# A change to a kernel

A Trainium2 kernel in raw Bass. Each change is traced through the code before it is run; then its result is given, and at the end why.

## The inputs

The reference program's inputs, by name, type and shape:

~~~text
x: float32 [3125, 256]
src: int32 [100000]
dst: int32 [100000]
L0_gnn_w_in: float32 [256, 256]
L0_gnn_b_in: float32 [256]
L0_gnn_ln1_g: float32 [2, 256]
L0_gnn_ln1_b: float32 [2, 256]
L0_gnn_ln2_g: float32 [2, 256]
L0_gnn_ln2_b: float32 [2, 256]
L0_gnn_wq: float32 [2, 256, 256]
L0_gnn_bq: float32 [2, 256]
L0_gnn_wk: float32 [2, 256, 256]
L0_gnn_bk: float32 [2, 256]
L0_gnn_wv: float32 [2, 256, 256]
L0_gnn_bv: float32 [2, 256]
L0_gnn_wo: float32 [2, 256, 256]
L0_gnn_bo: float32 [2, 256]
L0_gnn_w1: float32 [2, 256, 1024]
L0_gnn_b1: float32 [2, 1024]
L0_gnn_w2: float32 [2, 1024, 256]
L0_gnn_b2: float32 [2, 256]
L0_ffn_Wr: float32 [256, 8]
L0_ffn_br: float32 [8]
L0_ffn_W1: float32 [8, 256, 512]
L0_ffn_b1: float32 [8, 512]
L0_ffn_W2: float32 [8, 512, 256]
L0_ffn_b2: float32 [8, 256]
L0_ffn_gamma: float32 [256]
L0_ffn_beta: float32 [256]
~~~

## The kernel

This version passes the check below. Parts that the changes do not touch are left out, as marked.

~~~python
from contextlib import ExitStack
import concourse.bass as bass
from concourse import mybir
ALU = mybir.AluOpType
ACT = mybir.ActivationFunctionType
AX = mybir.AxisListType
F32 = mybir.dt.float32
BF16 = mybir.dt.bfloat16
I32 = mybir.dt.int32
U32 = mybir.dt.uint32
N, D, E = 3125, 256, 100000
H, DH = 8, 32
LAYERS, FFN = 2, 1024
NEXP, FE, TOPK = 8, 512, 2
EPS = 1e-5
CAPACITY = float(-(-(N * 125) // (NEXP * 100)))
P = 128
TN = 125
NT = N // TN
BT = 5
NBATCH = NT // BT
# ... lines 22 to 26 left out
NGRP = -(-NB // G)
# ... lines 28 to 38 left out
ROW = 2 * D
OWN = D - 2 * H
WOFF = D - H
MC = ROW - OWN
QC = D + H
QT = 26
RING = SLOTS * QD * ROW
# ... lines 46 to 52 left out
def hold(eng, sem, value, passed):
    eng.wait_ge(sem, value)
    eng.sem_inc(passed, 1)
# ... lines 56 to 58 left out
    def did(self, ins):
        ins.then_inc(self.sem, 1)
        self.n += 1
        return self.n
    def sync(self, eng, n=None):
        eng.wait_ge(self.sem, self.base + (self.n if n is None else n))
PASSES = {
    "in": ["norm", "turn", "proj", "norm", "turn", "qkv"],
    "mid": ["agg", "turn", "proj", "norm", "turn", "mlp", "norm", "turn", "qkv"],
    "last": ["agg", "turn", "proj", "norm", "turn", "mlp", "norm"],
    "moe": ["take", "turn", "mlp", "norm"],
}
def count(kind, *names):
    return sum(s in names for s in PASSES[kind])
# ... lines 73 to 79 stand in the diff
def program(nc, A, out):
    ctx = ExitStack()
    with ctx, nc.allow_non_contiguous_dma(reason="index tables and columns of vectors, once"):
        def sb(name, shape, dt=F32):
            return ctx.enter_context(nc.sbuf_tensor(name, shape, dt))
        def sem(name):
            return ctx.enter_context(nc.semaphore(name))
# ... lines 87 to 92 left out
        kv_table = scratch("kv_table", [N, ROW])
        kv_table2 = scratch("kv_table2", [N, ROW])
# ... lines 95 to 123 left out
        g_col = sb("g_col", [P, 4, 2])
# ... lines 125 to 129 left out
        ones = sb("ones", [P, P])
        half = sb("half", [P, BT])
        small = sb("small", [P, 64])
        stat = sb("stat", [TN, BT, 6])
# ... lines 134 to 137 left out
        def part(n, p=P):
            nonlocal o
            v = ring[0:p, o:o + n]
            o += n
            return v
        kv_b = part(BT * ROW, TN).rearrange("p (j c) -> p j c", j=BT)
        tok = part(BT * D, TN).rearrange("p (j c) -> p j c", j=BT)
        tok_T = part(2 * BT * TN).rearrange("p (a n) -> p a n", a=2)
        x_in = part(BT * D, TN).rearrange("p (j c) -> p j c", j=BT)
# ... lines 147 to 153 stand in the diff
        qr = part(BT * QC, TN).rearrange("p (j c) -> p j c", j=BT)
        o = at_tokens
        tokens = part(NT * D, TN).rearrange("p (t c) -> p t c", t=NT)
        at_late = o
        own_v = part(BT * D, TN).rearrange("p (j c) -> p j c", j=BT)
        home = part(BT * MC, TN).rearrange("p (j c) -> p j c", j=BT)
        w_up = part(2 * FFN).rearrange("p (a n) -> p a n", a=2)
        w_down = part(FFN // P * D).rearrange("p (f n) -> p f n", f=FFN // P)
        at_up = o
        up_T = part(FFN // P * BT * TN).rearrange("p (f n) -> p f n", f=FFN // P)
        at_rest = o
        assert o <= RING
        h_spare = kv_b.rearrange("p j c -> p (j c)")[:, 0:BT * D].rearrange("p (j c) -> p j c", j=BT)
        h_n = {"mid": x_in, "last": h_spare, "moe": h_spare}
        o = at_up
        l_max = part(4 * NB, H).rearrange("p (a b) -> p a b", a=4)
        l_ge = part(4 * H, HB).rearrange("p (a e h) -> p a e h", a=2, e=2)
        assert o <= at_rest
        o = at_rest
        l_first = part(2 * MC, HB).rearrange("p (a c) -> p a c", a=2)
        l_home = part(2 * MC, HB).rearrange("p (a c) -> p a c", a=2)
        l_same = part(2 * NB, HB).rearrange("p (a b) -> p a b", a=2)
        assert o <= RING
        o = at_late
        e_hot = part(NT * NB // 2, TN).bitcast(BF16).rearrange("p (t b) -> p t b", t=NT)
        e_step = part(NT * P // 2, TN).bitcast(BF16).rearrange("p (t b) -> p t b", t=NT)
        e_quads = part(NB * 2 * QD).bitcast(I32)
        e_rix = part(NB).bitcast(U32)
        e_iota = part(NB)
        e_cnt, e_c127, e_c0, e_base, e_nv1, e_first, e_cont, e_one, e_pass, e_t0, e_t1 = (part(NB) for _ in range(11))
# ... lines 184 to 222 left out
        bank = [ctx.enter_context(nc.psum_tensor(f"bank{i}", [P, 512], F32)) for i in range(8)]
# ... lines 224 to 227 left out
        S = {n: sem(n) for n in (
            "sp_passed", "pool_passed", "dve_passed", "act_passed", "pe_passed", "pool_const", "dst_in", "src_in", "ends_in", "pads", "zeroed", "prep", "prep_pe", "cuts_made", "ql_out", "quads_out",
            "rows_ix", "rows_in", "hots", "slot_ix", "quads_in", "pens_made", "pens_out", "pad_out",
            "w_in_dma", "w_pe", "w_dve", "w_step", "kv_out", "h_out", "q_out", "q_in", "out_done", "pass_over", "edges_over",
            "pens_in", "spread", "near", "hot_q", "q_ready", "q_used", "self_copied", "score",
            "chain", "lanes", "ends_kept", "weights", "z_sum", "w_ready", "wpos_near", "wpos", "agg", "evac", "agg_out0", "agg_out1", "agg_out2", "agg_out3", "ix_staged", "home_ix",
            "l_pe", "l_dve", "l_act", "l_in", "l_home", "l_put",
            "route", "route_dma", "route_pe", "route_act", "chosen")}
        gath = [sem(f"gath{s}") for s in range(SLOTS)]
        ONLY = {"x_late": ("last",), "home": ("mid", "last"), "kvc": ("in", "mid"), "up": ("mid", "last", "moe"), "gelu": ("mid", "last", "moe")}
        PS = {k: {n: sem(f"{n}_{k}") for n in (
            "x_in", "x_late", "out_free", "head", "stat", "rs_ready", "rs_step", "dve", "tok", "turned", "evac", "mm", "bank_free", "up", "gelu", "kvc", "done", "home")
            if k in ONLY.get(n, PASSES)} for k in PASSES}
        W_TOTAL = {"in": 10, "mid": 26, "last": 34}
        PASS_NO = {"in": 0, "mid": 1, "last": 2, "moe": 3}
        b2_rows = x_in[:, 0:TOPK, :]
        MLP_CUT = ((0, 3 * TN), (3 * TN, 2 * TN))
        def batches(eng, kind, one, between=None):
            if kind == "in":
                for it in range(NBATCH):
                    one(it, it == NBATCH - 1)
                    if between:
                        between(it)
            else:
                with eng.Fori(0, NBATCH - 1) as it:
                    one(it, False)
                one(NBATCH - 1, True)
# ... lines 255 to 263 left out
        vec, ten, sca, gps, syn = nc.vector, nc.tensor, nc.scalar, nc.gpsimd, nc.sync
        @block.sync
        def _(sp):
            sp.dma_start(o_dst, A["dst"].rearrange("(p c) -> p c", p=TN)).then_inc(S["dst_in"], 16)
            ends_of = A["dst"][0:FULLB * EBLK].rearrange("(b e) -> b e", e=EBLK)
# ... lines 269 to 271 left out
            sp.dma_start(o_src, A["src"].rearrange("(p c) -> p c", p=TN)).then_inc(S["src_in"], 16)
            def load_w(kind, layer):
                todo = []
                if kind == "in":
                    todo += [(w_sq[:, :, :], A["L0_gnn_w_in"].rearrange("(a p) n -> p a n", p=P)),
                             (bias_sq[:, :], A["L0_gnn_b_in"].rearrange("(a n) -> a n", a=1).to_broadcast([TN, D]))]
                else:
                    todo += [(w_sq[:, :, :], A["L0_gnn_wo"][layer].rearrange("(a p) n -> p a n", p=P)),
                             (bias_sq[:, :], A["L0_gnn_bo"][layer:layer + 1, :].to_broadcast([TN, D])),
                             (w_up[:, :, :], A["L0_gnn_w1"][layer].rearrange("(a p) n -> p a n", p=P)),
                             (up_bias[:, :], A["L0_gnn_b1"][layer].rearrange("(f p) -> p f", p=P)),
                             (w_down[:, :, :], A["L0_gnn_w2"][layer].rearrange("(f p) n -> p f n", p=P)),
                             (bias_down[:, :], A["L0_gnn_b2"][layer:layer + 1, :].to_broadcast([TN, D])),
                             (g_col[:, 2, :], A["L0_gnn_ln2_g"][layer].rearrange("(a p) -> p a", p=P)),
                             (g_col[:, 3, :], A["L0_gnn_ln2_b"][layer].rearrange("(a p) -> p a", p=P))]
                if kind in ("in", "mid"):
# ... lines 288 to 294 stand in the diff
                    sp.dma_start(o_, i_).then_inc(S["w_in_dma"], 16)
            def q_tiles(at, n):
                sp.dma_start(qs[:, bass.ds(at * QC, n * QC)].rearrange("p (t c) -> p t c", c=QC),
                             q_tab.rearrange("(t p) c -> p t c", p=P)[:, bass.ds(at, n), :]).then_inc(S["q_in"], 16)
            def dense(kind):
                s, no = PS[kind], PASS_NO[kind]
                n_tok, n_used = count(kind, "turn") * BT, count(kind, "proj", "mlp") * BT
                def rows(t, it, c0=0, c1=None):
                    return t.rearrange("(t p) c -> p t c", p=TN)[:, bass.ds(it * BT, BT), c0:c1]
                def load_x(it):
                    sp.dma_start(x_in[:, :, :], rows(A["x"], it)).then_inc(s["x_late" if kind == "last" else "x_in"], 16)
                def load_h(it):
                    sp.dma_start(h_n[kind][:, :, :], rows(h_dram, it)).then_inc(s["x_in"], 16)
                def load_v(it):
                    sp.dma_start(own_v[:, :, :], rows(kv_in, it, D, ROW)).then_inc(s["x_in"], 16)
                def batch(it, last):
                    if not last:
                        if kind == "in":
                            hold(sp, s["tok"], it * n_tok + BT, S["sp_passed"])
                            load_x(it + 1)
                        if kind in ("mid", "last"):
                            hold(sp, s["tok"], it * n_tok + BT, S["sp_passed"])
                            load_v(it + 1)
                            hold(sp, s["bank_free"], it * n_used + BT + 3, S["sp_passed"])
                            load_h(it + 1)
                        if kind == "last":
                            hold(sp, s["stat"], it * (2 * BT) + 2 * BT, S["sp_passed"])
                            load_x(it + 1)
                    if kind in ("in", "mid"):
                        for j in range(BT):
                            hold(sp, s["kvc"], it * BT + j + 1, S["sp_passed"])
                            sp.dma_start(kv_out.rearrange("(t p) c -> p t c", p=TN)[:, bass.ds(it * BT + j, 1), :],
                                         kv_b[:, j:j + 1, :]).then_inc(S["kv_out"], 16)
# ... lines 328 to 333 left out
                    else:
                        sp.dma_start(rows(h_dram, it), h_b[:, :, :]).then_inc(S["h_out"], 16)
                        if kind in ("in", "mid"):
                            sp.dma_start(rows(q_tab[0:N, :], it), qf).then_inc(S["q_out"], 16)
# ... lines 338 to 343 left out
                def between(it):
# ... lines 345 to 349 left out
                    if it == 1:
# ... lines 351 to 355 left out
                        for b in range(G):
                            n = len(range(b, NB, G))
                            rows_of = pens_d[b:b + (n - 1) * G + 1:G, :].rearrange("(a g) e -> a g e", a=1)
                            sp.dma_start(pens[LANES + b * H:LANES + (b + 1) * H, 0:n * P].rearrange("p (g e) -> p g e", e=P),
                                         rows_of.to_broadcast([H, n, P])).then_inc(S["pens_in"], 16)
# ... lines 361 to 363 left out
                sp.sem_inc(s["out_free"], 1)
# ... lines 365 to 387 left out
            def edges(layer):
                def put(b, i):
                    hold(sp, S["evac"], b + layer * NB + 1, S["sp_passed"])
# ... lines 391 to 403 left out
            load_w("mid", 0)
# ... lines 405 to 410 left out
            dense("mid")
            kv_in = kv_table2
            edges(1)
            sp.wait_ge(S["edges_over"], 2)
            load_w("last", 1)
            firsts(1)
            dense("last")
# ... lines 418 to 426 stand in the diff
                ex = sp.value_load(exp_ix[0:1, i:i + 1], min_val=0, max_val=NEXP - 1)
                sp.dma_start(w_up[:, :, i * FE:(i + 1) * FE], A["L0_ffn_W1"].rearrange("x (a p) n -> p (x a) n", p=P)[:, bass.ds(ex * 2, 2), :]).then_inc(r, 16)
                sp.dma_start(up_bias[:, i * f:(i + 1) * f], A["L0_ffn_b1"].rearrange("x (f p) -> p (x f)", p=P)[:, bass.ds(ex * f, f)]).then_inc(r, 16)
                sp.dma_start(w_down[:, i * f:(i + 1) * f, :], A["L0_ffn_W2"].rearrange("x (f p) n -> p (x f) n", p=P)[:, bass.ds(ex * f, f), :]).then_inc(r, 16)
                sp.dma_start(b2_rows[:, i, :], A["L0_ffn_b2"][bass.ds(ex, 1), :].to_broadcast([TN, D])).then_inc(r, 16)
            dense("moe")
        @block.gpsimd
        def _(pool):
# ... lines 435 to 452 left out
            def quad_rows(b0, b1):
                for b in range(b0, b1):
                    gps.indirect_dma_start(out=e_quads[:, b * 2 * QD:(b + 1) * 2 * QD], out_offset=None, in_=quads,
                                           in_offset=bass.IndirectOffsetOnAxis(ap=e_rix[:, b:b + 1], axis=0)).then_inc(S["quads_in"], 16)
            def dense(kind):
                s, n_norm = PS[kind], count(kind, "norm")
                def homes(it):
                    gps.tensor_copy(stage_h[:, :], home_ix[:, bass.ds(it * BT, BT)]).then_inc(S["ix_staged"], 1)
                    hold(pool, S["ix_staged"], it + {"mid": NGRP + 1, "last": 2 * NGRP + NBATCH + 1}[kind], S["pool_passed"])
                    for j in range(BT):
                        gps.indirect_dma_start(out=home[:, j, :], out_offset=None, in_=agg_d[0:NB * P, :],
                                               in_offset=bass.IndirectOffsetOnAxis(ap=stage_h[:, j:j + 1], axis=0)).then_inc(s["home"], 16)
                def batch(it, last):
# ... lines 466 to 468 left out
                    for k in range(n_norm):
                        hold(pool, s["stat"], it * (n_norm * BT) + (k + 1) * BT, S["pool_passed"])
                        gps.tensor_scalar(rs[:, :], mv[:, :, 1], EPS, 1.0, ALU.add, ALU.mult).then_inc(s["rs_step"], 1)
                        hold(pool, s["rs_step"], it * n_norm + k + 1, S["pool_passed"])
                        gps.tensor_tensor(rs[:, :], rs[:, :], half[0:TN, :], ALU.pow).then_inc(s["rs_ready"], 1)
# ... lines 474 to 516 left out
            pool.wait_ge(S["h_out"], NBATCH * 16)
            pool.wait_ge(S["q_out"], NBATCH * 16)
# ... lines 519 to 525 left out
            pool.wait_ge(S["h_out"], 2 * NBATCH * 16)
            pool.wait_ge(S["q_out"], 2 * NBATCH * 16)
# ... lines 528 to 533 left out
        def _(pe):
            pe.wait_ge(S["prep"], PREP_LESS)
            for t in range(NT):
                for a in range(2):
                    mm = ten.matmul(bank[3][0:TN, 480 + t:481 + t], n_less[:, a, t * TN:(t + 1) * TN], ones_b[0:LB, 0:1], start=(a == 0), stop=(a == 1))
            mm.then_inc(S["prep_pe"], 1)
            def slots_of_cuts():
                for t in range(NT):
                    pe.wait_ge(S["hots"], 2 * t + 2)
                    mm = ten.matmul(bank[2][:, 0:NB], e_step[:, t, :], e_hot[:, t, :], start=(t == 0), stop=(t == NT - 1))
                mm.then_inc(S["prep_pe"], 1)
                pe.wait_ge(S["prep"], PREP_CNT)
                ten.matmul(bank[3][:, 0:NB], row127, e_cnt, start=True, stop=True).then_inc(S["prep_pe"], 1)
                ten.matmul(bank[3][:, NB:2 * NB], row0, e_cnt, start=True, stop=True).then_inc(S["prep_pe"], 1)
                ten.matmul(bank[2][:, NB:2 * NB], shift, e_cnt, start=True, stop=True).then_inc(S["prep_pe"], 1)
                pe.wait_ge(S["prep"], PREP_SPREAD)
                for a in range(2):
                    mm = ten.transpose(bank[2][0:HB, a * P:(a + 1) * P], e_cnt[:, a * HB:(a + 1) * HB], ident[:, :])
                mm.then_inc(S["prep_pe"], 1)
                pe.wait_ge(S["prep"], PREP_ROWS)
                for n, x in enumerate((contn_row, e_t0, e_t1)):
                    for a in range(2):
                        mm = ten.transpose(bank[3][0:HB, (n * 2 + a) * H:(n * 2 + a + 1) * H], x[0:H, a * HB:(a + 1) * HB], ident[0:H, 0:H])
                for a in range(2):
                    mm = ten.transpose(bank[2][0:HB, a * P:(a + 1) * P], e_nrel[:, a * HB:(a + 1) * HB], ident[:, :])
                mm.then_inc(S["prep_pe"], 1)
            def fold(kind):
                pe.wait_ge(S["w_in_dma"], 16 * W_TOTAL[kind])
                mm = None
# ... lines 563 to 569 stand in the diff
                            mm = ten.matmul(bank[6][:, f:f + 1], w_up[:, a, f * P:(f + 1) * P], g_col[:, 3, a:a + 1], start=(a == 0), stop=(a == 1))
                mm.then_inc(S["w_pe"], 1)
            def dense(kind, between=None):
                s = PS[kind]
                n_turn, n_mm = count(kind, "turn") * BT, count(kind, "proj", "mlp", "qkv") * BT
                n_used = count(kind, "proj", "mlp") * BT
                n_mlp = FFN // P * 2
                FREE = [2, 3, 3, 4, 5]
                def batch(it, last):
                    turn = used = kvc = 0
                    for stage in PASSES[kind]:
                        if stage == "turn":
                            for j in range(BT):
                                pe.wait_ge(s["tok"], it * n_turn + turn + j + 1)
                                if j >= 2:
                                    pe.wait_ge(s["evac"], it * n_turn + turn + j - 1)
                                for a in range(2):
                                    mm = ten.transpose(bank[j % 2][:, a * TN:(a + 1) * TN], tok[:, j, a * P:(a + 1) * P], ident[0:TN, 0:TN])
                                mm.then_inc(s["turned"], 1)
                            turn += BT
                        elif stage == "proj":
                            for j in range(BT):
                                pe.wait_ge(s["evac"], it * n_turn + turn - BT + j + 1)
                                pe.wait_ge(s["bank_free"], it * n_used + used + FREE[j])
                                o_ = bank[4 + j % 3][0:TN, 0:D]
                                for a in range(2):
                                    mm = ten.matmul(o_, tok_T[:, a, j * TN:(j + 1) * TN], w_sq[:, a, :], start=(a == 0), stop=(a == 1))
                                mm.then_inc(s["mm"], 1)
                            used += BT
                        elif stage == "mlp":
                            pe.wait_ge(s["evac"], it * n_turn + turn)
                            for n in range(n_mlp):
                                f, (c0, cn) = n // 2, MLP_CUT[n % 2]
                                if n >= 4:
                                    pe.wait_ge(s["gelu"], it * n_mlp + n - 3)
                                for a in range(2):
                                    mm = ten.matmul(bank[n % 4][:, 0:cn], w_up[:, a, f * P:(f + 1) * P], tok_T[:, a, c0:c0 + cn], start=(a == 0), stop=(a == 1))
                                mm.then_inc(s["up"], 1)
                            pe.wait_ge(s["gelu"], it * n_mlp + n_mlp)
                            for j in range(BT):
                                pe.wait_ge(s["bank_free"], it * n_used + used + FREE[j])
                                o_ = bank[4 + j % 3][0:TN, 0:D]
                                for f in range(FFN // P):
                                    mm = ten.matmul(o_, up_T[:, f, j * TN:(j + 1) * TN], w_down[:, f, :], start=(f == 0), stop=(f == FFN // P - 1))
                                mm.then_inc(s["mm"], 1)
                            used += BT
                        elif stage == "qkv":
                            for j in range(BT):
                                pe.wait_ge(s["evac"], it * n_turn + turn - BT + j + 1)
# ... lines 619 to 627 stand in the diff
                g0, b0 = layer * NGRP, layer * NB
                def spread(k, i, n, fresh=False):
                    if not fresh:
                        hold(pe, S["near"], n * 2, S["pe_passed"])
                    ten.matmul(b_hot, ident_b[0:G, i:i + 1].to_broadcast([G, P]),
                               pens[0:G, bass.ds(k * P, P)], start=True, stop=True).then_inc(S["spread"], 1)
                def queries(i, n, t, fresh=False):
# ... lines 635 to 637 left out
                    for a in range(2):
                        mm = ten.matmul(b_q[i % 2][:, 0:QC], hot_q[:, i % 4, a * P:(a + 1) * P], qs[:, bass.ds(t * QC + a * QC, QC)],
                                        start=(a == 0), stop=(a == 1))
                    mm.then_inc(S["q_ready"], 1)
                def sums(par, i, n, fresh=False):
# ... lines 643 to 645 left out
                    if not fresh:
                        pe.wait_ge(S["evac"], n - 1)
                    for j in range(QD):
                        lo = OWN if j == 0 else D
                        mm = ten.matmul(b_acc[i % 2][:, lo - OWN:MC], hot_w[:, i % 4, :], chunk[:, s, j, lo:ROW], start=(j == 0), stop=(j == QD - 1), skip_group_check=True)
                    mm.then_inc(S["agg"], 1)
                def maxima(k, nk, n):
                    hold(pe, S["chain"], (k + g0) * CHAIN + (2 if n == 1 else 5), S["pe_passed"])
                    if n == 1:
                        mm = ten.transpose(b_ch[0:nk * H, 0:P], top[:, 0:nk * H], ident[:, :])
                    else:
                        mm = ten.transpose(b_ch[:, P:P + nk * H], m_lane[0:nk * H, :], ident[0:nk * H, 0:nk * H])
# ... lines 658 to 664 left out
                def step(k, par, tk, tn, first, nk, nn):
                    if nn:
                        t = tiles_of((k + 1) * G + 2, G if nn == G else nn - 2)
                    if not nn:
                        pe.wait_ge(S["near"], (b0 + NB) * 2)
# ... lines 670 to 683 left out
                pe.wait_ge(S["q_in"], (layer + 1) * (NBATCH + 1) * 16)
# ... lines 685 to 699 left out
            def links(layer):
# ... lines 701 to 711 left out
                for a in range(2):
                    for c in range(2):
                        mm = ten.matmul(bank[2 + a][0:HB, 0:MC], l_same[:, c, a * HB:(a + 1) * HB], l_first[:, c, :], start=(c == 0), stop=(c == 1))
# ... lines 715 to 724 left out
            fold("mid")
            pe.wait_ge(S["w_dve"], 2)
            dense("mid")
# ... lines 728 to 730 left out
            fold("last")
            pe.wait_ge(S["w_dve"], 3)
            dense("last")
            pe.wait_ge(S["pass_over"], 3)
            for a in range(2):
                for t in range(NT):
                    mm = ten.matmul(bank[0][:, a:a + 1], tokens[:, t, a * P:(a + 1) * P], ones[0:TN, 0:1], start=(t == 0), stop=(t == NT - 1))
            mm.then_inc(S["route_pe"], 1)
            pe.wait_ge(S["route_dma"], 64)
            pe.wait_ge(S["route"], R_MEAN)
# ... lines 741 to 747 stand in the diff
            dense("moe")
        @block.scalar
        def _(act):
            def dense(kind):
                s = PS[kind]
                n_turn, n_mm = count(kind, "turn") * BT, count(kind, "proj", "mlp", "qkv") * BT
                n_mlp = FFN // P * 2
                def batch(it, last):
                    turn = mm = 0
                    for stage in PASSES[kind]:
                        if stage == "turn":
                            for j in range(BT):
                                act.wait_ge(s["turned"], it * n_turn + turn + j + 1)
                                sca.activation(tok_T[:, :, j * TN:(j + 1) * TN], bank[j % 2][:, 0:2 * TN].rearrange("p (a n) -> p a n", a=2), ACT.Copy).then_inc(s["evac"], 1)
                            turn += BT
                        elif stage == "mlp":
                            for n in range(n_mlp):
# ... lines 765 to 781 stand in the diff
            def edges(layer):
                g0, b0 = layer * NGRP, layer * NB
                def node_near(i, n, fresh=False):
                    if not fresh:
                        hold(act, S["q_ready"], n - 3, S["act_passed"])
                    act.wait_ge(S["spread"], n + 1)
                    for a in range(2):
                        sca.activation(hot_q[:, i % 4, a * P:(a + 1) * P], b_hot, ACT.Abs, bias=row_of[:, a:a + 1]).then_inc(S["near"], 1)
                def node_hot(i, n):
                    act.wait_ge(S["near"], n * 2 + 2)
                    sca.activation(hot_q[:, i % 4, :], hot_q[:, i % 4, :], ACT.Relu, bias=ones[:, 0:1], scale=-1.0).then_inc(S["hot_q"], 1)
                def copy_self(par, i, n):
                    act.wait_ge(S["q_ready"], n + 1)
                    sca.activation(s5[:, par, i, :, QD], b_q[i % 2][:, D:QC], ACT.Copy).then_inc(S["self_copied"], 1)
                def place(b, i, n, fresh=False):
                    if not fresh:
                        hold(act, S["agg"], n - 3, S["act_passed"])
                    sca.activation(hot_w[:, i % 4, :], iota_f[:, 0:P], ACT.Abs, bias=nwpos[:, bass.ds(b, 1)]).then_inc(S["wpos_near"], 1)
                    act.wait_ge(S["wpos_near"], n + 1)
                    sca.activation(hot_w[:, i % 4, :], hot_w[:, i % 4, :], ACT.Relu, bias=ones[:, 0:1], scale=-1.0).then_inc(S["wpos"], 1)
                def evacuate(k, i, n, fresh=False):
                    if not fresh:
                        hold(act, S[f"agg_out{i % 4}"], k * (G // 4 * 16) + (layer * (NB // 4) + i // 4) * 16, S["act_passed"])
                    act.wait_ge(S["agg"], n + 1)
                    sca.activation(stage_o[:, i % 4, :], b_acc[i % 2][:, 0:MC], ACT.Copy).then_inc(S["evac"], 1)
                def ahead(k1, par1, i, nn, fresh=False):
                    n = k1 * G + (b0 + i)
# ... lines 809 to 813 left out
                def step(k, par, tk, tn, first, nk, nn):
# ... lines 815 to 819 left out
                    sca.activation(mtab[0:nk * H, :, bass.ds(k, 1)], m_lane[0:nk * H, ::P - 1].rearrange("p (e a) -> p e a", a=1), ACT.Copy).then_inc(S["ends_kept"], 1)
                    sca.activation(pen_now[:, :], pens[LANES:P, bass.ds((k + 1) * P if nn else 0, P + 1)], ACT.Copy).then_inc(S["ends_kept"], 1)
# ... lines 822 to 825 left out
                    sca.activation(w_of[par][:, 0:nk], s5[:, par, 0:nk, :, 0:QD].rearrange("p b h j -> p b j h"), ACT.Exp).then_inc(S["weights"], 1)
                    sca.activation(mine[:, :, 0, OWN:WOFF], s5[:, par, 0:nk, :, QD], ACT.Exp).then_inc(S["weights"], 1)
# ... lines 828 to 851 left out
            def links(layer):
                act.wait_ge(S["l_dve"], layer * L_DVE + L_ARG)
                sca.activation(l_max[:, 2:4, :], l_max[:, 2:4, :], ACT.Exp).then_inc(S["l_act"], 1)
# ... lines 855 to 861 left out
            for n, (at, i_, w, b_) in enumerate(((R_E1, 8, NEXP, 58), (R_E2, 16, NEXP, 58), (R_E3, 60, TOPK, 58))):
                act.wait_ge(S["route"], at)
                sca.activation(small[0:1, i_:i_ + w], small[0:1, i_:i_ + w], ACT.Exp, bias=small[0:1, b_:b_ + 1]).then_inc(S["route_act"], 1)
            dense("moe")
        @block.vector
        def _(v):
            tt, ts = vec.tensor_tensor, vec.tensor_scalar
            st = Steps(S["prep"])
            def do(ins):
                st.did(ins)
                st.sync(v)
# ... lines 873 to 904 left out
            def slots_of_cuts():
# ... lines 906 to 983 left out
                v.sem_inc(S["pens_made"], 1)
            def homes_of_nodes():
                do(tt(e_big.rearrange("p (t b) -> p t b", t=NT), e_hot, e_base[0:TN, :].rearrange("p (a b) -> p a b", a=1).to_broadcast([TN, NT, NB]), ALU.mult))
# ... lines 987 to 990 left out
                v.sem_inc(S["home_ix"], 1)
            def edges_of_slots():
# ... lines 993 to 997 left out
                do(vec.scalar_tensor_tensor(out=e_v, in0=e_v, scalar=1.0, in1=e_nv1.rearrange("p (b a) -> p b a", a=1).to_broadcast([P, NB, QD]), op0=ALU.add, op1=ALU.is_equal))
# ... lines 999 to 1002 left out
            def between(it):
                if it == 0:
                    slots_of_cuts()
                elif it == 1:
                    homes_of_nodes()
                elif it == NBATCH - 1:
                    edges_of_slots()
                    v.wait_ge(S["pens_in"], 2 * G * 16)
                    do(vec.tensor_copy(pen_now[:, :], pens[LANES:P, 0:P + 1]))
            def fold(kind):
                w = S["w_step"]
                n0 = {"in": 0, "mid": W_STEPS["in"], "last": W_STEPS["in"] + W_STEPS["mid"]}[kind]
                ws = Steps(w, n0)
# ... lines 1016 to 1023 stand in the diff
                    ws.sync(v)
                    ws.did(ts(row_qkv[:, 0:D], row_qkv[:, 0:D], sc, None, ALU.mult))
                if kind in ("mid", "last"):
                    ws.did(tt(up_bias[:, :], up_bias[:, :], bank[6][:, 0:FFN // P], ALU.add))
                    for a in range(2):
                        ws.did(ts(w_up[:, a, :], w_up[:, a, :], g_col[:, 2, a:a + 1], None, ALU.mult))
                ws.sync(v)
                assert ws.n == W_STEPS[kind], ws.n
                v.sem_inc(S["w_dve"], 1)
            def dense(kind, between=None):
                s = PS[kind]
                n_tok, n_mm = count(kind, "turn") * BT, count(kind, "proj", "mlp", "qkv") * BT
                n_used = count(kind, "proj", "mlp") * BT
                n_norm = count(kind, "norm")
                n_x = {"in": 16, "mid": 32, "last": 32, "moe": 16}[kind]
                def tokens_of(it):
                    return tokens[:, bass.ds(it * BT, BT), :]
                def norm(it, no, src, dst, ready, st, begun=False):
                    if not begun:
                        for j in range(BT):
                            st.did(vec.bn_stats(stat[:, j, :], src[:, j, :]))
                    hold(v, st.sem, st.base + st.n, S["dve_passed"])
                    for j in range(BT):
                        vec.bn_aggr(mv[:, j, :], stat[:, j, :]).then_inc(s["stat"], 1)
                    v.wait_ge(s["stat"], it * (n_norm * BT) + (no + 1) * BT)
                    v.wait_ge(s["rs_ready"], it * n_norm + no + 1)
# ... lines 1050 to 1057 left out
                def head(it):
                    st = Steps(s["head"], it * H_STEPS[kind])
                    if kind != "moe":
                        v.wait_ge(s["x_in"], it * n_x + n_x)
                    if kind in ("mid", "last"):
                        v.wait_ge(s["home"], it * (BT * 16) + BT * 16)
                    if kind == "in":
                        norm(it, 0, x_in, tok, s["tok"], st)
                    elif kind == "moe":
                        for j in range(BT):
                            vec.tensor_copy(tok[:, j, :], tokens[:, bass.ds(it * BT + j, 1), :].rearrange("p a c -> p (a c)")).then_inc(s["tok"], 1)
                        v.wait_ge(s["tok"], it * n_tok + BT)
                        st.did(bias(tokens_of(it), bias_down))
                    else:
# ... lines 1072 to 1080 left out
                        for j in range(BT):
                            tt(tok[:, j, :].rearrange("p (h d) -> p d h", h=H), own_v[:, j, :].rearrange("p (d h) -> p d h", h=H),
                               den[:, j:j + 1, :].to_broadcast([TN, DH, H]), ALU.mult).then_inc(s["tok"], 1)
                        st.did(bias(h_n[kind], bias_sq))
                    assert st.n == H_STEPS[kind], (kind, st.n)
                def batch(it, last):
# ... lines 1087 to 1089 left out
                    tiles = tokens_of(it) if kind in ("last", "moe") else None
                    stages = PASSES[kind][1:]
                    def next_head():
                        if not last:
                            v.wait_ge(s["evac"], it * n_tok + n_tok)
                            head(it + 1)
                    v.wait_ge(s["out_free"], it + 1)
                    if kind == "moe":
                        next_head()
                    for k, stage in enumerate(stages):
                        if stage in ("proj", "mlp"):
                            if k == 1 and kind != "in":
                                v.wait_ge(s["head"], it * H_STEPS[kind] + H_STEPS[kind])
                            x = tiles if kind == "moe" else h_b
# ... lines 1104 to 1108 left out
                            for j in range(BT):
                                v.wait_ge(s["mm"], it * n_mm + mm + j + 1)
# ... lines 1111 to 1113 left out
                                elif kind == "moe":
                                    ins = tt(tiles[:, j, :], tiles[:, j, :], r, ALU.add)
                                elif stage == "proj":
# ... lines 1117 to 1119 left out
                                ins.then_inc(s["bank_free"], 1)
# ... lines 1121 to 1125 left out
                            hold(v, s["bank_free"], it * n_used + used + 3, S["dve_passed"])
                        elif stage == "norm":
                            feeds = k + 1 < len(stages)
                            src = tiles if kind == "moe" else h_b
                            dst = tok if feeds else h_b if kind == "moe" else tiles
                            norm(it, norms, src, dst, s["tok"] if feeds else None, st, begun=True)
                            norms += 1
                            if feeds:
                                turns += 1
                                if "mlp" in stages[k:]:
                                    v.wait_ge(s["tok"], it * n_tok + turns * BT)
                                    st.did(bias(h_b, bias_down)); st.sync(v)
                                    if kind == "last":
                                        v.wait_ge(s["x_late"], it * 16 + 16)
                                        st.did(tt(h_b[:, :, :], h_b[:, :, :], x_in[:, :, :], ALU.add)); st.sync(v)
                                if turns == n_tok // BT:
                                    next_head()
# ... lines 1143 to 1150 stand in the diff
                    if kind == "moe":
                        v.wait_ge(s["x_in"], it * n_x + n_x)
                        gain, shift = bank[7][0:TN, 0:D], bank[7][0:TN, D:2 * D]
                        for x, op in ((gain, ALU.mult), (shift, ALU.add)):
                            for j in range(BT):
                                st.did(tt(h_b[:, j, :], h_b[:, j, :], x, op))
                            st.sync(v)
                        st.did(tt(h_b[:, :, :], h_b[:, :, :], h_n[kind][:, :, :], ALU.add)); st.sync(v)
                    assert st.n == D_STEPS[kind], (kind, st.n)
                    v.sem_inc(s["done"], 1)
                v.sem_inc(s["bank_free"], 3)
                head(0)
                batches(v, kind, batch, between)
                v.sem_inc(S["pass_over"], 1)
            def edges(layer):
                g0, b0 = layer * NGRP, layer * NB
                def scores(par, i, turn, n):
                    s = par * G + i
                    v.wait_ge(gath[s], turn * (QD * 16) + (layer * uses(s) + 1) * QD * 16)
                    v.wait_ge(S["self_copied"], n + 1)
                    k_ = chunk[:, s, :, 0:D]
                    q = b_q[i % 2][:, 0:D].rearrange("p (a w) -> p a w", a=1).to_broadcast([P, QD, D])
# ... lines 1173 to 1177 left out
                def weigh(par, i):
                    val = chunk[:, par * G + i, :, D:ROW].rearrange("p j (d h) -> p j d h", h=H)
                    w = w_of[par][:, i].rearrange("p j (a h) -> p j a h", a=1).to_broadcast([P, QD, DH, H])
                    tt(val, val, w, ALU.mult).then_inc(S["w_ready"], 1)
                def step(k, par, tk, tn, first, nk, nn):
                    n = k * G + b0
# ... lines 1184 to 1187 left out
                    ch.did(tt(s[:, :, :, 0:QD], s[:, :, :, 0:QD], pen[:, :, 0:QD].rearrange("p b (a j) -> p b a j", a=1).to_broadcast([P, nk, H, QD]), ALU.add))
# ... lines 1189 to 1193 left out
                    ch.did(tt(s[:, :, :, QD], s[:, :, :, QD], pen[:, :, QD:QD + 1].to_broadcast([P, nk, H]), ALU.add))
# ... lines 1195 to 1223 left out
                v.wait_ge(S["evac"], (layer + 1) * NB)
                v.sem_inc(S["edges_over"], 1)
            def links(layer):
# ... lines 1227 to 1249 left out
                for e, x in enumerate((l_first, l_home)):
# ... lines 1251 to 1253 left out
                    ls.did(tt(x, x, l_ge[:, :, e, :].rearrange("p a (c h) -> p a c h", c=1).to_broadcast([HB, 2, MC // H, H]), ALU.mult))
# ... lines 1255 to 1265 left out
            fold("mid")
            dense("mid")
            edges(1)
            links(1)
            fold("last")
            dense("last")
            st = Steps(S["route"])
            def col(c, n=NEXP):
                return small[0:1, c:c + n]
            def softmax_top(x, e_no, n=NEXP):
                do(vec.tensor_reduce(col(58, 1), col(x, n), AX.X, ALU.max))
                do(ts(col(58, 1), col(58, 1), -1.0, None, ALU.mult))
                assert st.n == (R_E1, R_E2, R_E3)[e_no], (e_no, st.n)
                v.wait_ge(S["route_act"], e_no + 1)
                do(vec.tensor_reduce(col(59, 1), col(x, n), AX.X, ALU.add))
                do(vec.reciprocal(col(59, 1), col(59, 1)))
            v.wait_ge(S["route_pe"], 1)
# ... lines 1283 to 1289 stand in the diff
            do(ts(col(24), col(16), CAPACITY, None, ALU.is_gt))
            do(ts(col(16), col(16), CAPACITY, None, ALU.max))
            do(vec.reciprocal(col(16), col(16)))
            do(ts(col(16), col(16), CAPACITY, -1.0, ALU.mult, ALU.add))
            do(tt(col(16), col(16), col(24), ALU.mult))
            do(ts(col(16), col(16), 1.0, None, ALU.add))
            do(tt(col(16), col(16), col(8), ALU.mult))
            softmax_top(16, 1)
            do(ts(col(16), col(16), col(59, 1), None, ALU.mult))
            for i in range(TOPK):
                do(vec.tensor_reduce(col(60 + i, 1), col(16), AX.X, ALU.max))
                do(ts(col(24), col(16), col(60 + i, 1), None, ALU.is_equal))
                do(ts(col(32), col(24), -99.0, 99.0, ALU.mult, ALU.add))
                do(tt(col(24), col(24), iota_f[0:1, 0:NEXP], ALU.mult))
                do(tt(col(32), col(32), col(24), ALU.add))
                do(vec.tensor_reduce(col(40 + i, 1), col(32), AX.X, ALU.min))
                do(ts(col(24), iota_f[0:1, 0:NEXP], col(40 + i, 1), -10.0, ALU.is_equal, ALU.mult))
                do(tt(col(16), col(16), col(24), ALU.add))
            vec.tensor_copy(exp_ix[:, :], col(40, TOPK)).then_inc(S["chosen"], 1)
            softmax_top(60, 2, TOPK)
            do(ts(col(62, TOPK), col(60, TOPK), col(59, 1), None, ALU.mult))
            assert st.n == R_TOPW, st.n
            v.wait_ge(S["route_pe"], 4)
# ... lines 1313 to 1339 left out
~~~

## The check

Each version is built for the chip and then run in the instruction-level simulator with its race detector on. The run must end, and the outputs must be finite and agree with the reference within bounds. A version can fail by a data race, a semaphore race, a deadlock, NaN or inf, wrong values, a read of memory that it has not written, or a refusal by the build. The simulator fills memory that was never written with NaN and refuses most reads of bytes that still belong to an earlier tile.

## Change 1, to the kernel above

~~~diff
--- before.py
+++ after.py
@@ -73,7 +73,7 @@
 R_MEAN, R_E1, R_E2, R_E3, R_TOPW, R_WEIGHTS = 1, 4, 17, 38, 41, 46
 W_STEPS = {"in": 7, "mid": 10, "last": 3}
 H_STEPS = {"in": 5, "mid": 6, "last": 6, "moe": 1}
-D_STEPS = {"in": 15, "mid": 21, "last": 17, "moe": 21}
+D_STEPS = {"in": 25, "mid": 31, "last": 17, "moe": 21}
 PREP_LESS, PREP_CNT, PREP_SPREAD, PREP_ROWS = 6, 27, 31, 93
 L_ARG, L_ON, L_FIRST, L_DVE = 8, 9, 11, 14
 QUADS_AT = (12, 64, 116, 168, NB)
@@ -147,7 +147,7 @@
         h_b = part(BT * D, TN).rearrange("p (j c) -> p j c", j=BT)
         w_qkv = part(2 * 3 * D).rearrange("p (a n) -> p a n", a=2)
         w_sq = part(2 * D).rearrange("p (a n) -> p a n", a=2)
-        row_qkv = part(3 * D, 1)
+        row_qkv = part(3 * D, TN)
         bias_sq, bias_down = part(D, TN), part(D, TN)
         at_tokens = o
         qf = part(BT * QC, TN).rearrange("p (j c) -> p j c", j=BT)
@@ -288,7 +288,7 @@
                     nl = 0 if kind == "in" else layer + 1
                     for i, n in enumerate("qkv"):
                         todo += [(w_qkv[:, :, i * D:(i + 1) * D], A[f"L0_gnn_w{n}"][nl].rearrange("(a p) n -> p a n", p=P)),
-                                 (row_qkv[:, i * D:(i + 1) * D], A[f"L0_gnn_b{n}"][nl:nl + 1, :])]
+                                 (row_qkv[:, i * D:(i + 1) * D], A[f"L0_gnn_b{n}"][nl:nl + 1, :].to_broadcast([TN, D]))]
                     todo += [(g_col[:, 0, :], A["L0_gnn_ln1_g"][nl].rearrange("(a p) -> p a", p=P)),
                              (g_col[:, 1, :], A["L0_gnn_ln1_b"][nl].rearrange("(a p) -> p a", p=P))]
                 for o_, i_ in todo:
@@ -418,9 +418,9 @@
             sp.wait_ge(S["pass_over"], 3)
             r = S["route_dma"]
             sp.dma_start(w_qkv[:, 0, 0:2 * NEXP].rearrange("p (a n) -> p a n", a=2), A["L0_ffn_Wr"].rearrange("(a p) n -> p a n", p=P)).then_inc(r, 16)
-            sp.dma_start(row_qkv[:, 0:NEXP], A["L0_ffn_br"].rearrange("(a n) -> a n", a=1)).then_inc(r, 16)
-            sp.dma_start(row_qkv[:, D:2 * D], A["L0_ffn_gamma"].rearrange("(a n) -> a n", a=1)).then_inc(r, 16)
-            sp.dma_start(row_qkv[:, 2 * D:3 * D], A["L0_ffn_beta"].rearrange("(a n) -> a n", a=1)).then_inc(r, 16)
+            sp.dma_start(row_qkv[0:1, 0:NEXP], A["L0_ffn_br"].rearrange("(a n) -> a n", a=1)).then_inc(r, 16)
+            sp.dma_start(row_qkv[0:1, D:2 * D], A["L0_ffn_gamma"].rearrange("(a n) -> a n", a=1)).then_inc(r, 16)
+            sp.dma_start(row_qkv[0:1, 2 * D:3 * D], A["L0_ffn_beta"].rearrange("(a n) -> a n", a=1)).then_inc(r, 16)
             sp.wait_ge(S["chosen"], 1)
             f = FE // P
             for i in range(TOPK):
@@ -563,7 +563,7 @@
                 if kind in ("in", "mid"):
                     for c0, c1, b in ((0, 512, bank[4]), (512, 768, bank[5])):
                         for a in range(2):
-                            mm = ten.matmul(b[0:1, 0:c1 - c0], g_col[:, 1, a:a + 1], w_qkv[:, a, c0:c1], start=(a == 0), stop=(a == 1))
+                            mm = ten.matmul(b[0:TN, 0:c1 - c0], g_col[:, 1, a:a + 1].to_broadcast([P, TN]), w_qkv[:, a, c0:c1], start=(a == 0), stop=(a == 1))
                 if kind in ("mid", "last"):
                     for f in range(FFN // P):
                         for a in range(2):
@@ -619,9 +619,8 @@
                                 if j >= 2:
                                     pe.wait_ge(s["kvc"], it * BT + j - 1)
                                 for c0, c1, b in ((0, 512, bank[4 + 2 * (j % 2)]), (512, 768, bank[5 + 2 * (j % 2)])):
-                                    ten.matmul(b[0:TN, 0:c1 - c0], ones[0:1, 0:TN], row_qkv[:, c0:c1], start=True, stop=False)
                                     for a in range(2):
-                                        mm = ten.matmul(b[0:TN, 0:c1 - c0], tok_T[:, a, j * TN:(j + 1) * TN], w_qkv[:, a, c0:c1], start=False, stop=(a == 1))
+                                        mm = ten.matmul(b[0:TN, 0:c1 - c0], tok_T[:, a, j * TN:(j + 1) * TN], w_qkv[:, a, c0:c1], start=(a == 0), stop=(a == 1))
                                 mm.then_inc(s["mm"], 1)
                 batches(pe, kind, batch, between)
             def edges(layer):
@@ -741,7 +740,7 @@
             for a in range(2):
                 mm = ten.matmul(bank[1][0:1, 0:NEXP], small[:, a:a + 1], w_qkv[:, 0, a * NEXP:(a + 1) * NEXP], start=(a == 0), stop=(a == 1))
             mm.then_inc(S["route_pe"], 1)
-            ten.matmul(bank[7][0:TN, :], ones[0:1, 0:TN], row_qkv[:, D:3 * D], start=True, stop=True).then_inc(S["route_pe"], 1)
+            ten.matmul(bank[7][0:TN, :], ones[0:1, 0:TN], row_qkv[0:1, D:3 * D], start=True, stop=True).then_inc(S["route_pe"], 1)
             pe.wait_ge(S["route"], R_TOPW)
             ten.matmul(bank[2][:, 0:TOPK], ones[0:1, :], small[0:1, 62:64], start=True, stop=True).then_inc(S["route_pe"], 1)
             pe.wait_ge(S["route"], R_WEIGHTS)
@@ -765,17 +764,6 @@
                                 f, (c0, cn) = n // 2, MLP_CUT[n % 2]
                                 act.wait_ge(s["up"], it * n_mlp + n + 1)
                                 sca.activation(up_T[:, f, c0:c0 + cn], bank[n % 4][:, 0:cn], ACT.Gelu, bias=up_bias[:, f:f + 1]).then_inc(s["gelu"], 1)
-                        elif stage == "qkv":
-                            act.wait_ge(s["out_free"], it + 1)
-                            if kind == "mid" or it:
-                                act.wait_ge(S["q_out"], it * 16 + PASS_NO[kind] * NBATCH * 16)
-                            for j in range(BT):
-                                act.wait_ge(s["mm"], it * n_mm + mm + j + 1)
-                                b0, b1 = bank[4 + 2 * (j % 2)], bank[5 + 2 * (j % 2)]
-                                sca.activation(qf[:, j, 0:D], b0[0:TN, 0:D], ACT.Copy)
-                                sca.activation(kv_b[:, j, 0:D], b0[0:TN, D:2 * D], ACT.Copy)
-                                sca.activation(kv_b[:, j, D:ROW].rearrange("p (d h) -> p h d", h=H),
-                                               b1[0:TN, 0:D].rearrange("p (h d) -> p h d", h=H), ACT.Copy).then_inc(s["kvc"], 1)
                         if stage in ("proj", "mlp"):
                             mm += BT
                 batches(act, kind, batch)
@@ -1016,8 +1004,8 @@
                 v.wait_ge(S["w_pe"], PASS_NO[kind] + 1)
                 sc = DH ** -0.5
                 if kind in ("in", "mid"):
-                    ws.did(tt(row_qkv[:, 0:512], row_qkv[:, 0:512], bank[4][0:1, 0:512], ALU.add))
-                    ws.did(tt(row_qkv[:, 512:768], row_qkv[:, 512:768], bank[5][0:1, 0:256], ALU.add))
+                    ws.did(tt(row_qkv[:, 0:512], row_qkv[:, 0:512], bank[4][0:TN, 0:512], ALU.add))
+                    ws.did(tt(row_qkv[:, 512:768], row_qkv[:, 512:768], bank[5][0:TN, 0:256], ALU.add))
                     for a in range(2):
                         ws.did(ts(w_qkv[:, a, 0:D], w_qkv[:, a, 0:D], g_col[:, 0, a:a + 1], sc, ALU.mult, ALU.mult))
                         ws.did(ts(w_qkv[:, a, D:3 * D], w_qkv[:, a, D:3 * D], g_col[:, 0, a:a + 1], None, ALU.mult))
@@ -1143,8 +1131,16 @@
                             else:
                                 st.sync(v)
                         elif stage == "qkv":
+                            if kind == "mid" or it:
+                                v.wait_ge(S["q_out"], it * 16 + PASS_NO[kind] * NBATCH * 16)
                             for j in range(BT):
-                                v.wait_ge(s["kvc"], it * BT + j + 1)
+                                v.wait_ge(s["mm"], it * n_mm + mm + j + 1)
+                                b0, b1 = bank[4 + 2 * (j % 2)][0:TN], bank[5 + 2 * (j % 2)][0:TN]
+                                st.did(tt(qf[:, j, 0:D], b0[:, 0:D], row_qkv[:, 0:D], ALU.add))
+                                st.did(tt(kv_b[:, j, 0:D], b0[:, D:2 * D], row_qkv[:, D:2 * D], ALU.add))
+                                tt(kv_b[:, j, D:ROW].rearrange("p (d h) -> p h d", h=H), b1[:, 0:D].rearrange("p (h d) -> p h d", h=H),
+                                   row_qkv[:, 2 * D:3 * D].rearrange("p (h d) -> p h d", h=H), ALU.add).then_inc(s["kvc"], 1)
+                                st.sync(v)
                                 st.did(tt(qr[:, j, 0:D], qf[:, j, 0:D], kv_b[:, j, 0:D], ALU.mult)); st.sync(v)
                                 st.did(vec.tensor_reduce(qf[:, j, D:QC], qr[:, j, 0:D].rearrange("p (h d) -> p h d", h=H), AX.X, ALU.add))
                             st.sync(v)
@@ -1283,7 +1279,7 @@
             do(ts(small[:, 0:2], bank[0][:, 0:2], 1.0 / N, None, ALU.mult))
             assert st.n == R_MEAN
             v.wait_ge(S["route_pe"], 2)
-            do(tt(col(8), bank[1][0:1, 0:NEXP], row_qkv[:, 0:NEXP], ALU.add))
+            do(tt(col(8), bank[1][0:1, 0:NEXP], row_qkv[0:1, 0:NEXP], ALU.add))
             softmax_top(8, 0)
             do(ts(col(8), col(8), col(59, 1), None, ALU.mult))
             do(ts(col(16), col(8), float(N), None, ALU.mult))
~~~

### Trace

1. Hunks in order.
 - D_STEPS: "in" 15→25, "mid" 21→31.
 - `row_qkv`: 1 partition becomes TN; free size stays 3*D.
 - `load_w`: the q, k, v bias DMAs broadcast to [125, 256]; counted on w_in_dma.
 - Routing DMAs: `row_qkv[0:1, ...]`, on route_dma.
 - PE `fold`: stationary operand g_col broadcast to [128, 125]; banks 4 and 5 written on 125 rows.
 - PE qkv: the bias matmul goes; `start=(a == 0)`; banks 4 to 7.
 - PE moe: `row_qkv[0:1, D:3 * D]` into bank 7.
 - ACT: the qkv branch goes, with waits on out_free, q_out and mm, the copies out of banks 4 to 7, and the kvc increment.
 - DVE `fold`: the adds take 125 rows.
 - DVE qkv: waits on q_out and mm, three adds per j out of banks 4 to 7, the kvc increment on the third.
 - DVE route: `row_qkv[0:1, 0:NEXP]`.

2. Step counts. Each j adds two `st.did` calls, so 5 × 2 = 10: 15+10 = 25 and 21+10 = 31. The third add counts on kvc instead. The "last" pass has no qkv stage and keeps 17. `assert st.n == D_STEPS[kind]` holds. The fold keeps two adds, so W_STEPS is unchanged.

3. Space. `part` advances `o` by `n` whatever `p` is, so no byte moves. Rows 0 to 124 of those 768 columns were previously unused by this part. The broadcast DMA writes all 125 rows, and `fold` waits `16 * W_TOTAL[kind]`, with the DMA count unchanged, before the rows are used.

4. Operands. Is the broadcast stationary legal? Contraction is over 128 partitions, output rows are 125, and the free step is 0, the form `ident_b[...].to_broadcast([G, P])` takes in `spread`. Outputs of 512 and 256 fp32 fit a 2 KiB bank. The DVE adds have one PSUM input and one SBUF input; the Trainium skill's PSUM page limits a VectorE instruction to one PSUM tensor input, and these keep to it. All operands start at partition 0. Closed.

5. Accumulation flags. With the bias matmul gone, `start=(a == 0)` opens each group and a=1 adds to it. The bias arrives in the DVE add. The scale on Q: `row_qkv[:, 0:D]` is multiplied by sc after `ws.sync(v)`, and w_qkv's Q part carries sc too, so the values are the same sum.

6. DVE stage inside. q_out guards qf: for "in", it=1 waits 16, for it=0 nothing; for "mid" it=0 waits 80. The removed out_free wait survives as `v.wait_ge(s["out_free"], it + 1)` before the stages. `st.sync(v)` orders the first two adds before qr reads qf and K. The third add writes V columns, which qr does not read, and SP waits on kvc. These reads are ordered.

7. PE's own progress inside the stage: j=2 waits kvc 5it+1, j=4 waits 5it+3. DVE waits mm 5 at a time in the same order, so no cycle appears. Bank 4/5 serve j=0, 2, 4; banks 6/7 serve j=1, 3. Reuse within one batch is covered by kvc.

8. Now the waits lost with the ACT block. After qkv of batch it, PE goes to batch it+1: ten transposes (two for each of five j) into banks 0 and 1, then proj j into `bank[4 + j % 3]`, banks 4, 5, 6. Its waits are `evac` and `bank_free`. What orders these writes after the reads of the last qkv outputs, j=3 in banks 6/7 and j=4 in 4/5?

9. bank_free for "in": n_used = 5, the preset is 3, batch 0's proj brings it to 8. Batch 1's proj waits 5+2 = 7, 5+3 = 8, 5+3 = 8 for j = 0, 1, 2. All are met by batch 0's proj evacuation, before DVE reaches qkv. For "mid", n_used = 10, the total after batch 0 is 13 and the waits are 12, 13, 13: also met. So bank_free does not cover it.

10. evac: formerly ACT read banks 4 to 7 for qkv and only then, in its own FIFO, did the next batch's `tok_T` copies that raise evac. A PE wait on the next evac therefore implied that the qkv reads were over. Now ACT has nothing to do in qkv, so its evac for batch it+1 depends only on `turned`, and that only on `tok`.

11. Does `tok` of batch it+1 depend on DVE's qkv reads? At the last norm, `if turns == n_tok // BT: next_head()` runs before the qkv stage; `head(it + 1)` writes tok there. For "in" it waits only evac 10it+10 and x_in before `norm`. So DVE queues tok for it+1, then the qkv adds. No edge from an add reaches tok.

12. Trip by hand, "in" it=2. DVE has issued tok for it=3 (count 35). PE issues qkv j=4 once kvc ≥ 13, which means j=2 was read. PE then transposes; ACT copies; evac reaches 31 to 35; bank_free needs 17, and is 3+15 = 18. PE writes bank 4 rows 0 to 124, while DVE's reads of j=3 and then j=4 (each followed by sync, a multiply and a reduce) may still be ahead. Nothing waits kvc 15 on PE. Bank 5 (j=1) and bank 6 (j=2, against qkv j=3) are exposed likewise.

13. Could `between` close it? On DVE it acts at it = 0, 1 and NBATCH-1, after the batch; PE's `between` body is left out, so the first boundaries may be ordered by it. The "mid" pass is a `Fori` with no between call inside, and PE's batch body for turn and proj is printed whole. There the gap remains on every trip.

14. Is the tok_T overwrite also open? ACT's copy for it+1 waits `turned`, raised by a PE transpose behind the qkv matmuls; the TensorE page states matmuls complete in program order. Closed.

15. Routing: `row_qkv[0:1, ...]` is consistent in DMA, matmul and DVE add.

16. Weighing: arithmetic, counts and legality hold. The fault is the unordered pair of a PE proj write to bank 4, 5 or 6 and the DVE qkv read of the previous batch, with the evac chain no longer carrying the order. The Trainium skill's PSUM page calls such an overlap on one bank and quadrant a collision. The race detector is expected to report it, ahead of any wrong value.

Verdict before the run: it fails with a data race (chance of passing: 5 in 100).

### Result

The version failed with a data race.

~~~text
PsumBankConflict: PSUM bank conflict (core 0): PE WRITE(bank4) and the earlier DVE READ(bank4) both use PSUM bank 4, partitions 0-31, and nothing orders them: the earlier instruction is DVE instruction #298 and engine PE is only synchronized with DVE instructions through #289.
Prior Instruction I-11605 : DVE TensorTensor out=[dt.float32@ring_set+2048:[[32768, 125], [1, 256]]] in=[dt.float32@bank4_set+256:[[512, 125], [1, 256]], dt.float32@ring_set+9954:[[32768, 125], [1, 256]]] op=AluOpType.add  update:S[dve_in]++1
Current Instruction I-3910 :  PE Matmult wait:S[bank_free_in]>=12 out=[dt.float32@bank4_set:[[512, 125], [1, 256]]] in=[dt.float32@ring_set+9186:[[32768, 128], [1, 256]], dt.float32@ring_set+3840:[[32768, 128], [1, 125]]] start_tensor_calc=True stop_tensor_calc=False tile_size=(128, 128) tile_position=(0, 0) 
~~~

## Trying a fix

Steps 8 to 12 found it: in "in", the wait for 12 is batch 2's proj j=0 and ring_set+2048 is batch 1's K add at j=4. PE must wait kvc `it * BT + BT` after qkv, which also guards later uses of banks 4 to 7.

~~~diff
--- before.py
+++ after.py
@@ -623,4 +623,5 @@
                                         mm = ten.matmul(b[0:TN, 0:c1 - c0], tok_T[:, a, j * TN:(j + 1) * TN], w_qkv[:, a, c0:c1], start=(a == 0), stop=(a == 1))
                                 mm.then_inc(s["mm"], 1)
+                            pe.wait_ge(s["kvc"], it * BT + BT)
                 batches(pe, kind, batch, between)
             def edges(layer):
~~~

The fifth kvc increment of a batch sits on the last V add, behind every DVE read of banks 4 to 7, so the next proj is ordered in both "in" and "mid". DVE's qkv adds need only matmuls already issued and earlier stores, and `next_head()` comes before them, so no cycle appears. No count or space changes. The remaining risk is another order once carried by ACT in a left-out line. Chance of passing: 82 in 100.

The patched version passed the check.

The pass confirms the cause: the wait gives PE the missing edge. Whether "mid" alone would have failed was not run, nor was the patched version run on a chip. "PE must wait kvc `it * BT + BT` after qkv" is too strong: a wait for `it * BT` before proj orders that write too. The place chosen also orders the next batch's transposes into banks 0 and 1 after those reads, which they do not need.

## Why change 1 failed

The deciding rule is the Trainium skill's PSUM page: two engines on one bank and quadrant at once collide, whatever the columns. In the passing kernel ACT read banks 4 to 7 and only then, on its FIFO queue, raised the next evac, so the same PE waits sufficed. A chip could be harmed (not run): PSUM_COLLISION, or proj overwriting columns still to be read.

The trace in hindsight. The forecast was right. Steps 9 to 12 decided it. The run met the gap at batch 1 to 2; step 12 traced 2 to 3, with correct counts (35, 17 against 18, kvc 13).

Step 3 is false in "Rows 0 to 124 of those 768 columns were previously unused by this part": row 0 held `row_qkv`, so only rows 1 to 124 were unused. Step 7 is false in "DVE waits mm 5 at a time": it waits one per j, `it * n_mm + mm + j + 1`. Step 10 is too strong in "and that only on `tok`": PE's transposes also wait evac from j = 2 on and stand behind the kvc wait of qkv j=4, though neither covers the reads of j=3 and j=4.

Step 13 rested on PE's left-out `between`; the report at the second boundary shows that nothing there ordered that pair. Its gap in "mid" was not seen to fail; the patched version has the same wait there.

To carry over. When PSUM evacuation moves to another engine, check for each later access to those banks by another engine which wait implied the old reads were over through the old engine's queue order, and whether that wait or another still comes after the new reads.
